# A change to a kernel

A Trainium2 kernel in raw Bass for eight cores. Each change is traced through the code before it is run; then its result is given, and at the end why.

## The inputs

From the reference program:

~~~python
kernel_name = 'mk_seq_postln_d1_jaxref_1024_0634b2'
def setup_inputs(seed: int = 0):
    np.random.seed(seed)
    _w = jnp.asarray
    def _L0_attn_setup():
        import jax, jax.numpy as jnp
        import numpy as np
        B, S, E, H, D = (2, 2048, 1024, 16, 64)
        key = jax.random.key(seed)
        ks = jax.random.split(key, 9)
        sc = 0.02
        return {'x': jax.random.normal(ks[0], (B, S, E), dtype=jnp.float32), 'Wq': jax.random.normal(ks[1], (H, E, D), dtype=jnp.float32) * sc, 'bq': jax.random.normal(ks[2], (H, D), dtype=jnp.float32) * sc, 'Wk': jax.random.normal(ks[3], (H, E, D), dtype=jnp.float32) * sc, 'bk': jax.random.normal(ks[4], (H, D), dtype=jnp.float32) * sc, 'Wv': jax.random.normal(ks[5], (H, E, D), dtype=jnp.float32) * sc, 'bv': jax.random.normal(ks[6], (H, D), dtype=jnp.float32) * sc, 'Wo': jax.random.normal(ks[7], (E, E), dtype=jnp.float32) * sc, 'bo': jax.random.normal(ks[8], (E,), dtype=jnp.float32) * sc}
    _L0_attn_in = _L0_attn_setup()
    def _L0_ffn_setup():
        import jax, jax.numpy as jnp
        import numpy as np
        DIM = 1024
        HIDDEN = 3072
        SCALE = 1.0 / 127.0
        def _dequant(w_int, dtype):
            return w_int.astype(dtype) * jnp.asarray(SCALE, dtype)
        key = jax.random.key(seed)
        k_x, k_g, k_u, k_d = jax.random.split(key, 4)
        x = jax.random.normal(k_x, (4, 2048, DIM), dtype=jnp.float32)
        w_gate = jax.random.randint(k_g, (HIDDEN, DIM), -127, 128, dtype=jnp.int32)
        w_up = jax.random.randint(k_u, (HIDDEN, DIM), -127, 128, dtype=jnp.int32)
        w_down = jax.random.randint(k_d, (DIM, HIDDEN), -127, 128, dtype=jnp.int32)
        return {'x': x, 'w_gate': w_gate, 'w_up': w_up, 'w_down': w_down}
    _L0_ffn_in = _L0_ffn_setup()
    _d = {
        "L0_attn_x": _L0_attn_in["x"],
        "L0_attn_Wq": _L0_attn_in["Wq"],
        "L0_attn_bq": _L0_attn_in["bq"],
        "L0_attn_Wk": _L0_attn_in["Wk"],
        "L0_attn_bk": _L0_attn_in["bk"],
        "L0_attn_Wv": _L0_attn_in["Wv"],
        "L0_attn_bv": _L0_attn_in["bv"],
        "L0_attn_Wo": _L0_attn_in["Wo"],
        "L0_attn_bo": _L0_attn_in["bo"],
        "L0_ffn_w_gate": _L0_ffn_in["w_gate"],
        "L0_ffn_w_up": _L0_ffn_in["w_up"],
        "L0_ffn_w_down": _L0_ffn_in["w_down"],
    }
    _x0 = _d["L0_attn_x"]
    _d["L0_attn_x"] = jax.random.normal(jax.random.fold_in(jax.random.key(seed), 1), (4, 4096, 1024), dtype=_x0.dtype)
    del _x0
    return _d
~~~

## The kernel

This version passes the check below. Parts that the changes do not touch are left out, as marked.

~~~python
# ... lines 1 to 3 stand in the diff
import concourse.bass as bass
import concourse.mybir as mybir
from concourse.bass_utils import run_bass_kernel_spmd
F32 = mybir.dt.float32
BF16 = mybir.dt.bfloat16
I32 = mybir.dt.int32
AF = mybir.ActivationFunctionType
ALU = mybir.AluOpType
SEQ, EMB, NHEAD, DHEAD, HID = 4096, 1024, 16, 64, 3072
NPAIR, NEC, NHC = 8, 8, 24
NQ = 2048
NTC = SEQ // 128
# ... lines 16 to 212 stand in the diff
        return self.unit_no[unit] + 1
def build():
    nc = bass.Bass("TRN2", target_bir_lowering=False)
    es = ExitStack()
    d = {}
    for name, shape, dt in [
        ('x', (8, 128, NEC, 512), F32), ('xq', (NQ, EMB), F32),
        ('wq', (NPAIR, 128, NEC, 128), F32), ('wk', (NPAIR, 128, NEC, 128), F32),
# ... lines 221 to 229 left out
    es.enter_context(nc.sbuf_tensor('arena', [128, 207 * KB], mybir.dt.uint8))
    def place(name, kb, shape, dt):
        return nc.alloc_sbuf_tensor_at(name, list(shape), dt, offset=SBUF0 + int(kb * KB))
    o_allT = place('o_allT', 0, [128, NPAIR, NQ], BF16)
    x1T = place('x1T', 0, [128, NEC, NQ], BF16)
    xT = place('xT', 32, [128, NEC, SEQ], BF16)
    x1 = place('x1', 32, [128, 16, EMB], BF16)
    y2 = place('y2', 64, [128, NY2, EMB], F32)
    wgb = place('wgb', 80, [128, 4, NEC, 128], BF16)
    wub = place('wub', 88, [128, 4, NEC, 128], BF16)
    V2 = place('V2', 96, [128, 2, NTC, 4, 65], BF16)
    wo_sb = place('wo_sb', 96, [128, NPAIR, EMB], BF16)
    hT = place('hT', 96, [128, NHC, 1024], BF16)
    K2T = place('K2T', 129, [128, 2, SEQ], BF16)
    y1 = place('y1', 129, [128, 2, EMB], F32)
    Q2T = place('Q2T', 145, [128, 2, NQ], BF16)
    wd_sb = place('wd_sb', 144, [128, NHC, EMB], BF16)
    wq_sb = place('wq_sb', 153, [128, 2, NEC, 128], BF16)
# ... lines 248 to 256 stand in the diff
    rec = place('rec', 206.5, [128, 2, 2, 2], F32)
    bv_sb = place('bv_sb', 206.65625, [128, NPAIR], F32)
    bq_sb = place('bq_sb', 206.6875, [128, NPAIR], F32)
    bk_sb = place('bk_sb', 206.71875, [128, NPAIR], F32)
    eps_sb = place('eps_sb', 206.75, [128, 1], F32)
    st = place('st', 206.78125, [128, 2, 2, 6], F32)
# ... lines 263 to 279 stand in the diff
    sem_preset = sem('sem_preset')
    sem_x0 = [sem(f'sem_x0{i}') for i in range(4)]
    sem_xin = [None] + [sem(f'sem_xin{i}') for i in range(1, 8)]
    sem_wk = [sem(f'sem_wk{i}') for i in range(2)]
    sem_wq = [sem(f'sem_wq{i}') for i in range(2)]
    sem_wv = [sem(f'sem_wv{i}') for i in range(2)]
    sem_wo = sem('sem_wo')
    sem_wgu = [sem(f'sem_wgu{i}') for i in range(4)]
    sem_wd = sem('sem_wd')
    sem_bo = [sem(f'sem_bo{i}') for i in range(12)]
    sem_xq = [sem(f'sem_xq{i}') for i in range(12)]
    sem_unit = sem('sem_unit')
    sem_ev = sem('sem_ev')
    sem_s = sem('sem_s')
# ... lines 294 to 301 stand in the diff
    sem_rs = sem('sem_rs')
    sem_n = sem('sem_n')
    sem_g = sem('sem_g')
    sem_u = sem('sem_u')
    sem_silu = sem('sem_silu')
    sem_h = sem('sem_h')
    sem_y = [sem(f'sem_y{i}') for i in range(NY2)]
    consts = [('bq', bq_sb), ('bk', bk_sb), ('bv', bv_sb), ('mk', mask_sb), ('ident', ident)]
    with nc.Block() as block:
        @block.sync
        def _(sp):
            for name, dst in consts:
                sp.dma_start(dst[:], d[name]).then_inc(sem_const, 16)
            for qt in range(16):
                if qt < 2:
                    sp.wait_ge(sem_unit, plan.done('V', 3, 15))
                elif qt == 5:
                    sp.wait_ge(sem_unit, plan.done('K', 7, 7))
                    sp.wait_ge(sem_unit, plan.done('Q', 7, 3))
                elif qt >= 12:
                    sp.wait_ge(sem_ev, plan.done('W', xq_slot(qt), 1))
                sp.dma_start(xq_sb[xq_slot(qt)][:], d['bo']).then_inc(sem_bo[xq_slot(qt)], 16)
            for j in range(16):
                sp.wait_ge(sem_n, 16 + j + 1)
                sp.dma_start(y[j * 128:(j + 1) * 128], y2[:, j % NY2]).then_inc(sem_y[j % NY2], 16)
            for i in range(NY2):
# ... lines 328 to 337 stand in the diff
                if g >= 2:
                    pool.wait_ge(sem_unit, plan.done('V', g - 2, 15))
                pool.dma_start(wv_sb[:, g % 2], d['wv'][g]).then_inc(sem_wv[g % 2], 16)
            def load_x(b):
                pool.dma_start(xT[:, :, b * 512:(b + 1) * 512], d['x'][b]).then_inc(sem_xin[b], 16)
            def add_rows(qt):
                slot = xq_slot(qt)
                pool.wait_ge(sem_bo[slot], 16 * (qt // 12 + 1))
                pool.dma_start(xq_sb[slot][:], d['xq'][qt * 128:(qt + 1) * 128],
                               accum_op=ALU.add).then_inc(sem_xq[slot], 16)
            def load_gu(i):
                if i >= 4:
                    pool.wait_ge(sem_u, plan.waves.index((i - 4, 1)) + 1)
                hc = i % NHC
                pool.dma_start(wgb[:, i % 4], d['wg'][hc]).then_inc(sem_wgu[i % 4], 16)
                pool.dma_start(wub[:, i % 4], d['wu'][hc]).then_inc(sem_wgu[i % 4], 16)
            pool.dma_start(wk_sb[:, 0], d['wk'][0]).then_inc(sem_wk[0], 16)
            for i in range(4):
                ecs = slice(2 * i, 2 * i + 2)
                pool.dma_start(xT[:, ecs, 0:512], d['x'][0][:, ecs, :]).then_inc(sem_x0[i], 16)
            load_v(0)
            load_x(1)
            pool.dma_start(wq_sb[:, 0], d['wq'][0]).then_inc(sem_wq[0], 16)
            load_x(2)
            pool.memset(eps_sb[:], EPS).then_inc(sem_preset, 1)
            for a in range(2):
                pool.memset(V2[:, a, :, :, 64:65], 1.0).then_inc(sem_preset, 1)
# ... lines 365 to 369 left out
            load_v(2)
            load_qk(3)
# ... lines 372 to 378 stand in the diff
            pool.wait_ge(sem_unit, plan.done('K', 7, 7))
            pool.wait_ge(sem_unit, plan.done('Q', 7, 3))
            for i in range(4):
                load_gu(i)
            for qt in range(5, 16):
# ... lines 384 to 393 stand in the diff
                load_gu(2 + c)
            for i in range(8, 2 * NHC):
                load_gu(i)
        @block.tensor
        def _(pe):
            def project(unit, ps, first, last):
                kind, a, i = unit
                if kind == 'K':
                    if first == 0:
                        pe.wait_ge(sem_wk[a % 2], 16 * (a // 2 + 1))
                        if a == 0 and i:
                            pe.wait_ge(sem_xin[i], 16)
# ... lines 406 to 420 stand in the diff
                        pe.wait_ge(sem_wv[a % 2], 16 * (a // 2 + 1))
                    for j in range(2 * first, 2 * last):
                        h, ec = j // NEC, j % NEC
                        c = 2 * i + h
                        inst = pe.matmul(ps[:, h * 256:(h + 1) * 256],
                                         xT[:, ec, c * 128:(c + 1) * 128],
                                         wv_sb[:, a % 2, ec, :],
                                         start=(ec == 0), stop=(ec == NEC - 1))
                return inst
            def rows_out(unit, ps, first, last):
# ... lines 431 to 454 stand in the diff
            def down(unit, ps):
                _, qt, half = unit
                if qt == 0 and half == 0:
                    pe.wait_ge(sem_wd, 16 * 6)
                if qt % 4 == 0 and half == 0:
# ... lines 460 to 514 stand in the diff
                    pe.wait_ge(sem_ev, plan.done('T', q1 // 128 + 3))
# ... lines 516 to 539 stand in the diff
                    elif unit[0] == 'Y':
                        inst = down(unit, ps)
                    else:
                        inst = project(unit, ps, first, last)
                    if last == plan.SIZE[unit[0]]:
                        inst.then_inc(sem_unit, 1)
                elif what == 'S':
# ... lines 547 to 552 stand in the diff
        def _(act):
            act.wait_ge(sem_preset, 3)
# ... lines 555 to 563 stand in the diff
                    act.activation(ln_sb[:, no % 2], mv[:, no % 2, 1:2], AF.Ln,
                                   bias=eps_sb[:]).then_inc(sem_ln, 1)
                    act.wait_ge(sem_ln, no + 1)
                    act.activation(rs[:, no % 2], ln_sb[:, no % 2], AF.Exp,
                                   scale=-0.5).then_inc(sem_rs, 1)
                else:
                    act.wait_ge(sem_g, no + 1)
                    if no >= 2:
                        act.wait_ge(sem_h, no - 1)
                    act.activation(gs[:, no % 2], ps_s[no % 2][:, 0, :], AF.Silu,
                                   scale=1.0 / 127.0).then_inc(sem_silu, 1)
        @block.vector
        def _(dve):
# ... lines 577 to 601 stand in the diff
                    dve.wait_ge(sem_bn, 2 * norm + 2)
                    dve.bn_aggr(mv[:, norm % 2, :], st[:, norm % 2]).then_inc(sem_mv, 1)
            def rows_out(unit, ps, no):
                _, qt, half = unit
                cols = slice(half * 512, (half + 1) * 512)
                if half == 0:
# ... lines 608 to 614 stand in the diff
                _, qt, half = unit
# ... lines 616 to 656 stand in the diff
                        src, dst = y1[:, no % 2], x1[:, no]
                    else:
                        src = dst = y2[:, (no - 16) % NY2]
                    dve.tensor_scalar(dst, src, mv[:, no % 2, 0:1], rs[:, no % 2],
                                      ALU.subtract, ALU.mult).then_inc(sem_n, 1)
                else:
                    i, half = plan.waves[no]
                    q0 = half * 512
                    dve.wait_ge(sem_u, no + 1)
                    dve.wait_ge(sem_silu, no + 1)
                    if no == 48:
                        dve.wait_ge(sem_unit, plan.done('Y', 7, 1))
                    dve.tensor_mul(hT[:, hslot(i % NHC), q0:q0 + 512], ps_s[no % 2][:, 1, :],
                                   gs[:, no % 2]).then_inc(sem_h, 1)
    es.close()
    return nc
def _prep_shared(inp):
    bf = ml_dtypes.bfloat16
# ... lines 675 to 713 left out
def _key_order(r):
    own = np.arange(64 * r, 64 * r + 64)
    return np.concatenate([own, (own + 64) % 128])
def _mask(r):
    keys, rows = _key_order(r), np.arange(64 * r, 64 * r + 64)
# ... lines 719 to 741 left out
~~~

## The check

Each version is built for the chip and then run in the instruction-level simulator with its race detector on. The run must end, and the outputs must be finite and agree with the reference within bounds. A version can fail by a data race, a semaphore race, a deadlock, NaN or inf, wrong values, a read of memory that it has not written, or a refusal by the build. The simulator fills memory that was never written with NaN and refuses most reads of bytes that still belong to an earlier tile.

## Change 1, to the kernel above

~~~diff
--- before.py
+++ after.py
@@ -1,3 +1,4 @@
+import itertools
 import numpy as np
 import ml_dtypes
 from contextlib import ExitStack
@@ -16,197 +17,242 @@
 SCALE = 0.125
 FS2 = 1.0 / (127.0 * 127.0)
 EPS = 1e-5
-NSLOT = 8
+NSLOT = 3
+NROWS = 7
 NY2 = 4
 SBUF0 = 16512
 KB = 1024
 class Plan:
-    SIZE = dict(K=8, Q=8, V=8, W=8, Y=24, O=1, T=2)
+    SIZE = dict(K=8, Q=8, q=4, V=8, W=8, Y=24, T=2)
+    SCORES, PRODUCTS, CHANGE, EXP, MASK, EVICT, DIVIDE = 0.5, 0.55, 0.5, 2.1, 1.3, 5, 6
     def __init__(self):
+        self.halves = []
+        self.block_end = []
+        self.masked = {}
+        for p in range(NPAIR):
+            for t in range(8):
+                c = 4 * t
+                own = [[(kc, 0, 256)] for kc in range(c + 2)] + [[(c + 2, 0, 128), (c + 3, 128, 128)]]
+                for i, pieces in enumerate(own):
+                    if i >= c:
+                        self.masked.setdefault(self.tile(len(self.halves), 1), len(self.masked))
+                    self.halves.append((p, t, pieces, i))
+                self.block_end.append(len(self.halves) - 1)
+        n = len(self.halves)
         self.tiles = []
-        self.blocks = []
-        self.block_tiles = []
-        self.block_of = []
+        self.completes = []
+        for h in range(0, n, 6):
+            own = [(k, i) for k in range(h, min(h + 6, n)) for i in range(2)]
+            for m in (h // 3, h // 3 + 1):
+                here = [x for x in own if self.tile(*x) == m]
+                if here:
+                    self.tiles.append(here)
+                    self.completes.append([k for k, i in here if i == 1])
         self.units = []
         self.unit_no = {}
+        self.bank = []
+        self.before = []
+        self.last_in = [None] * 3
         self.pe = []
         self.act = []
         self.dve = []
-        self.next_out = 0
-        self.masked = {}
-        for p in range(NPAIR):
-            for t in range(4):
-                c = 8 * t
-                own = [[(kc, 0, 512)] for kc in range(c + 2)]
-                own += [[(c + 2, 0, 384), (c + 6, 384, 128)], [(c + 3, 0, 384), (c + 7, 384, 128)],
-                        [(c + 4, 0, 256), (c + 5, 256, 256)]]
-                first = len(self.tiles)
-                for i, pieces in enumerate(own):
-                    if i >= c:
-                        self.masked[len(self.tiles)] = len(self.masked)
-                    self.tiles.append((p, t, pieces, i))
-                    self.block_of.append(len(self.blocks))
-                self.blocks.append((p, t))
-                self.block_tiles.append(range(first, len(self.tiles)))
         self.waves = [(i, half) for half in range(2) for i in range(4)]
         self.waves += [(i, half) for i in range(4, 2 * NHC) for half in range(2)]
-        self._first_units()
+        for i, u in enumerate((('K', 0, 0), ('V', 0, 0), ('V', 0, 1), ('q', 0, 0),
+                               ('K', 0, 1), ('q', 0, 1), ('V', 0, 2), ('V', 0, 3))):
+            self._unit(*u, bank=i % 3)
         self._attention()
         self._network()
-    def _first_units(self):
-        for u in (('K', 0, 0), ('V', 0, 0), ('V', 0, 1), ('K', 0, 1), ('Q', 0, 0), ('V', 0, 2), ('V', 0, 3)):
-            self._unit(*u)
     def _attention(self):
         n = len(self.tiles)
         shares = self._shares()
         norms = {}
+        todo = []
+        clock = act = 0
+        exp_end = {}
+        exp_ready = {}
+        bank_free = o_free = 0
         ready = []
         for g in range(0, n, 2):
-            for m in (g, g + 1):
+            here = [m for m in (g, g + 1) if m < n]
+            for m in here:
+                clock = max(clock, exp_end.get(m - 2, 0)) + self.SCORES * len(self.tiles[m]) / 2
+                act = exp_end[m] = max(act, clock) + self.EXP * len(self.tiles[m]) / 2
                 self.pe.append(('S', m))
                 self.act.append(('X', m))
-            self.act.extend(('R', qt) for qt in norms.get(g - 2, ()))
-            for m in (g - 1, g):
+                exp_ready[m] = act + 1
                 if m in self.masked:
-                    self.dve.append(('M', m))
-            self.dve.extend(('N', qt) for qt in norms.get(g - 4, ()))
-            ready += range(max(g - 2, 0), g)
-            starts = [i for i, m in enumerate(ready) if i and self.tiles[m][3] == 0]
-            if starts:
-                for m in ready[:starts[0]]:
-                    self._products(m)
-                ready = ready[starts[0]:]
-            here = shares.get(g, ())
-            for u, first, last in here:
-                if first == 0:
-                    self._new(*u)
-                no = self.unit_no[u]
-                self.pe.append(('U', (no, first, last)))
-                if last == self.SIZE[u[0]]:
-                    self.dve.append(('E', no))
-                    if u[0] == 'W' and u[2] == 1:
-                        norms.setdefault(g, []).append(u[1])
-            if starts and sum(last - first for _, first, last in here) < 6:
-                continue
-            for m in ready:
-                self._products(m)
-            ready = []
-        assert not ready
-        self.dve.append(('M', n - 1))
-        self.late = [qt for g in sorted(norms) for qt in norms[g] if g >= n - 4]
-        self.late_r = [qt for g in sorted(norms) for qt in norms[g] if g >= n - 2]
-    def _products(self, m):
-        self.pe.append(('P', m))
-        own = self.block_tiles[self.block_of[m]]
-        if m >= own[-2]:
-            self.dve.append(('D', (self.block_of[m], m - own[-2])))
+                    todo.append((act, ('M', m)))
+                    exp_ready[m] += self.MASK * sum(len(self.halves[h][2])
+                                                    for h in self.completes[m] if self.diagonal(h))
+            for qt in norms.get(g - 2, ()):
+                self.act.append(('R', qt))
+                todo.append((act + 3, ('N', qt)))
+            clock += self.CHANGE
+            for m in (g - 2, g - 1):
+                if m >= 0:
+                    ready += self.completes[m]
+            queue = list(shares.get(g, ()))
+            while queue or ready:
+                may_u = queue and (queue[0][1] > 0 or clock >= bank_free)
+                p_time = 0
+                if ready:
+                    p_time = exp_ready[self.tile(ready[0], 1)]
+                    if self.halves[ready[0]][3] == 0:
+                        p_time = max(p_time, o_free)
+                may_p = ready and clock >= p_time
+                border = any(self.halves[h][3] == 0 for h in ready[1:])
+                if not may_u and not may_p:
+                    if not queue and self.halves[ready[0]][3] == 0 and g < n - 2:
+                        break
+                    clock = min(([bank_free] if queue else []) + ([p_time] if ready else []))
+                elif may_u and not (may_p and border):
+                    u, first, last = queue.pop(0)
+                    if first == 0:
+                        self._new(*u)
+                    no = self.unit_no[u]
+                    self.pe.append(('U', (no, first, last)))
+                    clock += last - first
+                    if last == self.SIZE[u[0]]:
+                        todo.append((clock, ('E', no)))
+                        bank_free = clock + self.EVICT
+                        if u[0] == 'W' and u[2] == 1:
+                            norms.setdefault(g, []).append(u[1])
+                else:
+                    h = ready.pop(0)
+                    block = self._products(h)
+                    clock += self.PRODUCTS
+                    if block is not None:
+                        todo.append((clock, ('D', block)))
+                        o_free = clock + self.DIVIDE
+            clock += self.CHANGE
+        self.late_p = ready + self.completes[n - 1]
+        self.dve += [what for _, what in sorted(todo, key=lambda x: x[0])]
+        done = {what for what in self.dve if what[0] == 'N'}
+        self.late = [qt for g in sorted(norms) for qt in norms[g] if ('N', qt) not in done]
+    @staticmethod
+    def tile(h, i):
+        return h // 6 * 2 + (h % 6 // 2 * 2 + i) // 3
+    def diagonal(self, h):
+        return self.halves[h][3] >= 4 * self.halves[h][1]
+    def _products(self, h):
+        self.pe.append(('P', h))
+        if h not in self.block_end:
+            return None
+        block = self.block_end.index(h)
+        if block:
+            self.pe.append(('O', block - 1))
+        return block
     def _shares(self):
-        def rows(qts):
-            out = []
-            for qt in qts:
-                out += [('W', qt, 0), ('W', qt, 1)]
-                if qt:
-                    out.append(('T', qt - 1))
-            return out
         out = {}
         for first, last, units in [
-                (0, 2, [('K', 0, 2), ('V', 0, 4)]), (2, 4, [('V', 0, 5), ('K', 0, 3), ('Q', 0, 1)]),
-                (4, 6, [('V', 0, 6), ('V', 0, 7)]),
-                (6, 18, [('K', 0, 4), ('V', 0, 8), ('V', 0, 9), ('K', 0, 5), ('Q', 0, 2), ('V', 0, 10), ('V', 0, 11)]),
-                (18, 38, [('K', 0, 6), ('V', 0, 12), ('V', 0, 13), ('K', 0, 7), ('Q', 0, 3), ('V', 0, 14), ('V', 0, 15)])]:
+                (0, 2, [('K', 0, 2), ('q', 0, 2)]), (2, 4, [('V', 0, 4), ('V', 0, 5)]),
+                (4, 6, [('K', 0, 3), ('q', 0, 3)]), (6, 8, [('V', 0, 6), ('V', 0, 7)]),
+                (8, 20, [('K', 0, 4), ('q', 0, 4), ('V', 0, 8), ('V', 0, 9),
+                         ('K', 0, 5), ('q', 0, 5), ('V', 0, 10), ('V', 0, 11)]),
+                (20, 36, [('K', 0, 6), ('q', 0, 6), ('V', 0, 12), ('V', 0, 13),
+                          ('K', 0, 7), ('q', 0, 7), ('V', 0, 14), ('V', 0, 15)])]:
             self._spread(out, [(0, last, u) for u in units], range(first, last, 2))
+        def step(p, t=0):
+            return (self.block_end[8 * p + t - 1] + 1) // 6 * 2 if p or t else 0
         units = []
         for p in range(1, NPAIR):
-            for t in range(4):
-                for u in (('K', p, 2 * t), ('K', p, 2 * t + 1), ('Q', p, t)):
-                    units.append((68 * (p - 1), self.block_tiles[4 * p + t][0] // 2 * 2, u))
+            for t in range(8):
+                units.append((step(p - 1) + 2, step(p, t), ('K', p, t)))
+                if t % 2 == 0:
+                    units.append((step(p - 1) + 2, step(p, t), ('Q', p, t // 2)))
         for a in range(1, 4):
             for i in range(16):
-                units.append((68 * (2 * a - 2) + 2 if a > 1 else 0,
-                              self.block_tiles[8 * a + i // 4][0] // 2 * 2 + 2, ('V', a, i)))
-        self._spread(out, sorted(units, key=lambda x: x[1]), range(38, 486, 2))
-        self._spread(out, [], range(486, 488, 2))
-        self._spread(out, [(0, 544, u) for u in rows(range(7))], range(488, 544, 2))
-        assert self.next_out == 31
+                units.append((step(2 * a - 2) + 6 if a > 1 else 0, step(2 * a, i // 2) + 2, ('V', a, i)))
+        self._spread(out, sorted(units, key=lambda x: x[1]), range(36, 326, 2))
+        rows = []
+        for qt in range(NROWS):
+            rows += [('W', qt, 0), ('W', qt, 1)]
+            if qt:
+                rows.append(('T', qt - 1))
+        self._spread(out, [(0, len(self.tiles) + 1, u) for u in rows], range(326, len(self.tiles), 2))
         return out
     def _spread(self, out, units, steps):
         left = sum(self.SIZE[x[2][0]] for x in units)
         now, done = None, 0
+        due = 0
         for i, g in enumerate(steps):
             here = out[g] = []
-            room = -(-left // (len(steps) - i))
-            while room > 0 and (now or units):
+            due += left / len(steps)
+            while now or units:
                 if not now:
                     may = [x for x in units if x[0] <= g]
-                    if not may:
+                    if not may or due < 2 and i < len(steps) - 1:
                         break
                     now = may[0]
                     units.remove(now)
                 size = self.SIZE[now[2][0]]
-                share = min(room, size - done) if size >= 8 else size
+                share = size - done if due >= size - done - 2.5 or size < 8 or i == len(steps) - 1 else 4
                 here.append((now[2], done, done + share))
                 done += share
-                left -= share
-                room -= share
+                due -= share
                 if done < size:
                     break
                 assert g < now[1], (g, now)
                 now, done = None, 0
-                if self._out_ready(g):
-                    here.append((('O', self.next_out), 0, 1))
-                    self.next_out += 1
+                if due < 8 and i < len(steps) - 1:
                     break
-            if not here and self._out_ready(g):
-                here.append((('O', self.next_out), 0, 1))
-                self.next_out += 1
         assert not units and not now
-    def _out_ready(self, g):
-        return self.next_out < 31 and (self.block_tiles[self.next_out][-1] + 1) // 2 * 2 + 4 <= g
     def _waves(self, *ws):
         for w in ws:
             self.pe.append(('G', w))
             self.act.append(('G', w))
             self.dve.append(('H', w))
     def _network(self):
-        n = len(self.tiles)
-        self._unit('W', 7, 0)
-        self._products(n - 2)
-        self._products(n - 1)
-        self.act.extend(('R', qt) for qt in self.late_r)
-        self.dve.extend(('N', qt) for qt in self.late)
+        ring = itertools.cycle((0, 2, 1))
+        def unit(*u):
+            self._unit(*u, bank=next(ring))
+        unit('W', NROWS, 0)
+        for h in self.late_p:
+            block = self._products(h)
+            if block is not None:
+                self.dve.append(('D', block))
+        for qt in self.late:
+            if ('R', qt) not in self.act:
+                self.act.append(('R', qt))
+            self.dve.append(('N', qt))
         w = 0
-        for qt in range(7, 16):
-            if qt > 7:
-                self._unit('T', qt - 2)
-                self._unit('W', qt, 0)
+        for qt in range(NROWS, 16):
+            if qt > NROWS:
+                unit('T', qt - 2)
+                unit('W', qt, 0)
                 self.dve.append(('N', qt - 1))
-            self._unit('W', qt, 1)
-            if qt == 8:
-                self._unit('O', 31)
+            unit('W', qt, 1)
+            if qt == NROWS + 1:
+                self.pe.append(('O', len(self.block_end) - 1))
+                self.dve.append(('B', len(self.block_end) - 1))
             self._waves(w)
             self.act.append(('R', qt))
             w += 1
-        self._unit('T', 14)
+        unit('T', 14)
         self.dve.append(('N', 15))
         self._waves(w)
-        self._unit('T', 15)
+        unit('T', 15)
         self._waves(*range(w + 1, 48))
         for half in range(2):
             if half:
                 self._waves(*range(48, 96))
             for qt in range(8 * half, 8 * half + 8):
-                self._unit('Y', qt, 0)
+                unit('Y', qt, 0)
                 if qt % 8:
                     self.dve.append(('N', 16 + qt - 1))
-                self._unit('Y', qt, 1)
+                unit('Y', qt, 1)
                 self.act.append(('R', 16 + qt))
             self.dve.append(('N', 16 + qt))
-    def _new(self, *unit):
-        self.unit_no[unit] = len(self.units)
+    def _new(self, *unit, bank=0):
+        no = self.unit_no[unit] = len(self.units)
         self.units.append(unit)
-        return self.unit_no[unit]
-    def _unit(self, *unit):
-        u = self._new(*unit)
+        self.bank.append(bank)
+        self.before.append(self.last_in[bank])
+        self.last_in[bank] = no
+        return no
+    def _unit(self, *unit, bank=0):
+        u = self._new(*unit, bank=bank)
         self.pe.append(('U', (u, 0, self.SIZE[unit[0]])))
         self.dve.append(('E', u))
     def done(self, *unit):
@@ -248,9 +294,9 @@
     wk_sb = place('wk_sb', 157, [128, 2, NEC, 128], BF16)
     wv_sb = place('wv_sb', 161, [128, 2, NEC, 256], BF16)
     xq_sb = [place(f'xq_sb{i}', kb, [128, EMB], F32)
-             for i, kb in enumerate((161, 165, 185, 194, 200, 64, 68, 72, 76, 60, 56, 52))]
-    PT = place('PT', 169, [128, NSLOT, 2, 512], BF16)
-    o_nat = place('o_nat', 192, [128, 2, 4, 128], BF16)
+             for i, kb in enumerate((161, 165, 187, 194, 200, 64, 68, 72, 76, 60, 56, 52))]
+    PT = place('PT', 169, [128, NSLOT, 6, 512], BF16)
+    o_nat = place('o_nat', 192, [128, 2, 2, 128], BF16)
     gs = place('gs', 198, [128, 2, 512], BF16)
     ident = place('ident_sb', 206, [128, 128], BF16)
     mask_sb = place('mask_sb', 206.25, [128, 128], BF16)
@@ -263,17 +309,20 @@
     mv = place('mv', 206.875, [128, 2, 2], F32)
     ln_sb = place('ln_sb', 206.90625, [128, 2, 1], F32)
     rs = place('rs', 206.9375, [128, 2, 1], F32)
-    ps_s = [es.enter_context(nc.psum_tensor(f'ps_s{i}', [128, 2, 512], F32)) for i in range(2)]
-    ps_u = [es.enter_context(nc.psum_tensor(f'ps_u{i}', [128, 512], F32)) for i in range(2)]
-    ps_o = [es.enter_context(nc.psum_tensor(f'ps_o{i}', [128, 2, 2, 65], F32)) for i in range(2)]
-    def own(ec, qt):
-        return xT[:, ec, qt * 1024:(qt + 1) * 1024].rearrange("p (c k) -> p c k", k=128)[:, :, 0:64]
+    ps_s = [es.enter_context(nc.psum_tensor(f'ps_s{i}', [128, 3, 512], F32)) for i in range(2)]
+    ps_u = es.enter_context(nc.psum_tensor('ps_u', [128, 512], F32))
+    bank_o = es.enter_context(nc.psum_tensor('bank_o', [128, 512], F32))
+    ps_o = bank_o[:, 0:260].rearrange("p (q h f) -> p q h f", q=2, h=2)
+    ps_t = bank_o[:, 260:388].bitcast(BF16)
+    unit_banks = [ps_u[:], ps_s[0][:, 2, :], ps_s[1][:, 2, :]]
+    def own(ec, q0, n):
+        return xT[:, ec, 2 * q0:2 * (q0 + n)].rearrange("p (c k) -> p c k", k=128)[:, :, 0:64]
     def hslot(hc):
         return (hc + 8) % NHC
     def xq_slot(qt):
         return qt if qt < 12 else qt - 9
     plan = Plan()
-    ntile = len(plan.tiles)
+    ntile, nhalf, nblock = len(plan.tiles), len(plan.halves), len(plan.block_end)
     def sem(name):
         return es.enter_context(nc.semaphore(name))
     sem_const = sem('sem_const')
@@ -294,8 +343,10 @@
     sem_exp = sem('sem_exp')
     sem_mask = sem('sem_mask')
     sem_pv = sem('sem_pv')
-    sem_rec = [sem(f'sem_rec{i}') for i in range(2)]
-    sem_o = [sem(f'sem_o{i}') for i in range(2)]
+    sem_rec = sem('sem_rec')
+    sem_o = sem('sem_o')
+    sem_tr = sem('sem_tr')
+    sem_ot = sem('sem_ot')
     sem_bn = sem('sem_bn')
     sem_mv = sem('sem_mv')
     sem_ln = sem('sem_ln')
@@ -328,10 +379,12 @@
                 sp.wait_ge(sem_y[i], 16 * (16 // NY2))
         @block.gpsimd
         def _(pool):
+            def last_q(p):
+                return ('Q', p, 3) if p else ('q', 0, 7)
             def load_qk(p):
                 if p >= 2:
                     pool.wait_ge(sem_unit, plan.done('K', p - 2, 7))
-                    pool.wait_ge(sem_unit, plan.done('Q', p - 2, 3))
+                    pool.wait_ge(sem_unit, plan.done(*last_q(p - 2)))
                 pool.dma_start(wk_sb[:, p % 2], d['wk'][p]).then_inc(sem_wk[p % 2], 16)
                 pool.dma_start(wq_sb[:, p % 2], d['wq'][p]).then_inc(sem_wq[p % 2], 16)
             def load_v(g):
@@ -372,7 +425,7 @@
             load_v(3)
             for p in range(4, NPAIR):
                 load_qk(p)
-            pool.wait_ge(sem_pv, plan.block_tiles[4 * 5 + 3][-1] + 1)
+            pool.wait_ge(sem_pv, plan.block_end[8 * 5 + 7] + 1)
             pool.dma_start(wo_sb[:], d['wo']).then_inc(sem_wo, 16)
             for qt in range(5):
                 add_rows(qt)
@@ -384,10 +437,10 @@
                 add_rows(qt)
             def load_wd(c):
                 pool.dma_start(wd_sb[:, 4 * c:4 * c + 4], d['wd'][:, 4 * c:4 * c + 4]).then_inc(sem_wd, 16)
-            pool.wait_ge(sem_pv, ntile)
+            pool.wait_ge(sem_pv, nhalf)
             for c in range(3):
                 load_wd(c)
-            pool.wait_ge(sem_unit, plan.done('O', 31))
+            pool.wait_ge(sem_tr, nblock)
             load_gu(4)
             for c in range(3, 6):
                 load_wd(c)
@@ -406,15 +459,16 @@
                     for ec in range(first, last):
                         if a == 0 and i == 0 and ec % 2 == 0:
                             pe.wait_ge(sem_x0[ec // 2], 16)
-                        inst = pe.matmul(ps[:], wk_sb[:, a % 2, ec, :],
+                        inst = pe.matmul(ps, wk_sb[:, a % 2, ec, :],
                                          xT[:, ec, i * 512:(i + 1) * 512],
                                          start=(ec == 0), stop=(ec == NEC - 1))
-                elif kind == 'Q':
+                elif kind in 'Qq':
                     if first == 0:
                         pe.wait_ge(sem_wq[a % 2], 16 * (a // 2 + 1))
-                    for ec in range(first, last):
-                        inst = pe.matmul(ps[:].rearrange("p (c k) -> p c k", k=64),
-                                         wq_sb[:, a % 2, ec, :], own(ec, i),
+                    n = 512 if kind == 'Q' else 256
+                    for ec in range(NEC * first // plan.SIZE[kind], NEC * last // plan.SIZE[kind]):
+                        inst = pe.matmul(ps[:, 0:n].rearrange("p (c k) -> p c k", k=64),
+                                         wq_sb[:, a % 2, ec, :], own(ec, n * i, n),
                                          start=(ec == 0), stop=(ec == NEC - 1))
                 else:
                     if first == 0:
@@ -431,24 +485,22 @@
                 _, qt, half = unit
                 if first == 0:
                     pe.wait_ge(sem_wo, 16)
-                    pe.wait_ge(sem_ev, plan.done('O', 4 * 7 + qt // 4))
+                    pe.wait_ge(sem_ot, 8 * 7 + qt // 2 + 1)
                 for hdc in range(first, last):
-                    inst = pe.matmul(ps[:], o_allT[:, hdc, qt * 128:(qt + 1) * 128],
+                    inst = pe.matmul(ps, o_allT[:, hdc, qt * 128:(qt + 1) * 128],
                                      wo_sb[:, hdc, half * 512:(half + 1) * 512],
                                      start=(hdc == 0), stop=(hdc == NPAIR - 1))
                 return inst
-            def block_out(b, ps):
+            def block_out(b):
                 if b == 0:
                     pe.wait_ge(sem_const, 16 * len(consts))
+                pe.wait_ge(sem_o, b + 1)
                 for i in range(2):
-                    pe.wait_ge(sem_o[i], b + 1)
-                out = ps[:].bitcast(BF16)
-                for i in range(4):
-                    inst = pe.transpose(out[:, i * 128:(i + 1) * 128], o_nat[:, b % 2, i, :], ident[:])
-                return inst
+                    inst = pe.transpose(ps_t[:, i * 128:(i + 1) * 128], o_nat[:, b % 2, i, :], ident[:])
+                inst.then_inc(sem_tr, 1)
             def transposed(qt, ps):
                 pe.wait_ge(sem_n, qt + 1)
-                out = ps[:].bitcast(BF16).rearrange("p (e k) -> p e k", k=128)
+                out = ps.bitcast(BF16).rearrange("p (e k) -> p e k", k=128)
                 for ec in range(NEC):
                     inst = pe.transpose(out[:, ec, :], x1[:, qt, ec * 128:(ec + 1) * 128], ident[:])
                 return inst
@@ -460,55 +512,63 @@
                     last = ((qt // 8 + 1) * NHC - 1, qt % 8 // 4)
                     pe.wait_ge(sem_h, plan.waves.index(last) + 1)
                 for hc in range(NHC):
-                    inst = pe.matmul(ps[:], hT[:, hslot(hc), (qt % 8) * 128:(qt % 8 + 1) * 128],
+                    inst = pe.matmul(ps, hT[:, hslot(hc), (qt % 8) * 128:(qt % 8 + 1) * 128],
                                      wd_sb[:, hc, half * 512:(half + 1) * 512],
                                      start=(hc == 0), stop=(hc == NHC - 1))
                 return inst
-            def scores(g):
-                p, t, pieces, place = plan.tiles[g]
-                if place == 0:
-                    pe.wait_ge(sem_ev, plan.done('K', p, 2 * t + 1))
-                    pe.wait_ge(sem_ev, plan.done('Q', p, t))
-                if g >= 2:
-                    pe.wait_ge(sem_exp, g - 1)
-                for kc, c0, n in pieces:
-                    for h in range(2):
-                        r = slice(64 * h, 64 * h + 64)
-                        inst = pe.matmul(ps_s[g % 2][:, h, c0:c0 + n],
+            def scores(m):
+                if m >= 2:
+                    pe.wait_ge(sem_exp, m - 1)
+                else:
+                    for no, bank in enumerate(plan.bank[:8]):
+                        if bank == m + 1:
+                            pe.wait_ge(sem_ev, no + 1)
+                for h, i in plan.tiles[m]:
+                    p, t, pieces, place = plan.halves[h]
+                    if place == 0 and i == 0:
+                        pe.wait_ge(sem_ev, plan.done('K', p, t))
+                        if p == 0:
+                            pe.wait_ge(sem_ev, plan.done('q', p, t))
+                        elif t % 2 == 0:
+                            pe.wait_ge(sem_ev, plan.done('Q', p, t // 2))
+                    r = slice(64 * i, 64 * i + 64)
+                    bank = (h % 6 // 2 * 2 + i) % 3
+                    for kc, c0, n in pieces:
+                        c = h % 2 * 256 + c0
+                        inst = pe.matmul(ps_s[m % 2][:, bank, c:c + n],
                                          K2T[r, p % 2, kc * 128:(kc + 1) * 128],
-                                         Q2T[r, p % 2, (t + 1) * 512 - n:(t + 1) * 512],
-                                         start=True, stop=True, tile_position=(64 * h, 0))
+                                         Q2T[r, p % 2, (t + 1) * 256 - n:(t + 1) * 256],
+                                         start=True, stop=True, tile_position=(64 * i, 0))
                 inst.then_inc(sem_s, 1)
-            def products(g):
-                p, t, pieces, place = plan.tiles[g]
-                b = plan.block_of[g]
-                if g == 0:
+            def products(h):
+                p, t, pieces, place = plan.halves[h]
+                m, slot, bank = plan.tile(h, 1), h // 6 % NSLOT, h % 6 // 2 * 2
+                if h == 0:
                     pe.wait_ge(sem_preset, 3)
                 if place == 0:
-                    pe.wait_ge(sem_ev, plan.done('V', p // 2, 4 * t + 3))
-                    if b:
-                        for i in range(2):
-                            pe.wait_ge(sem_o[i], b)
-                if g in plan.masked:
-                    pe.wait_ge(sem_mask, plan.masked[g] + 1)
+                    pe.wait_ge(sem_ev, plan.done('V', p // 2, 2 * t + 1))
+                    if p or t:
+                        pe.wait_ge(sem_o, 8 * p + t)
+                if plan.diagonal(h):
+                    pe.wait_ge(sem_mask, plan.masked[m] + 1)
                 else:
-                    pe.wait_ge(sem_exp, g + 1)
+                    pe.wait_ge(sem_exp, m + 1)
                 for kc, c0, n in pieces:
                     for i in range(n // 128):
-                        qt = 4 - n // 128 + i
-                        for h in range(2):
-                            inst = pe.matmul(ps_o[qt // 2][:, qt % 2, h, :],
-                                             PT[:, g % NSLOT, h, c0 + 128 * i:c0 + 128 * i + 128],
-                                             V2[:, (p // 2) % 2, kc, 2 * (p % 2) + h, :],
-                                             start=(kc == 0 and qt % 2 == 0 and h == 0),
-                                             stop=(kc == 8 * t + 2 * qt + 1), skip_group_check=True)
+                        qt = 2 - n // 128 + i
+                        c = h % 2 * 256 + c0 + 128 * i
+                        for k in range(2):
+                            inst = pe.matmul(ps_o[:, qt, k, :], PT[:, slot, bank + k, c:c + 128],
+                                             V2[:, (p // 2) % 2, kc, 2 * (p % 2) + k, :],
+                                             start=(kc == 0 and qt == 0 and k == 0),
+                                             stop=(kc == 4 * t + 2 * qt + 1), skip_group_check=True)
                 inst.then_inc(sem_pv, 1)
             def wave(w):
                 i, half = plan.waves[w]
-                bank, hc = ps_s[w % 2], i % NHC
+                hc = i % NHC
                 q1 = (i // NHC) * 1024 + half * 512
                 if w < 2:
-                    pe.wait_ge(sem_exp, ntile - 1 + w)
+                    pe.wait_ge(sem_exp, ntile)
                 if half == 0:
                     pe.wait_ge(sem_wgu[i % 4], 32 * (i // 4 + 1))
                 if hc == 0:
@@ -516,24 +576,24 @@
                 if w >= 2:
                     pe.wait_ge(sem_silu, w - 1)
                 for ec in range(NEC):
-                    inst = pe.matmul(bank[:, 0, :], wgb[:, i % 4, ec, :], x1T[:, ec, q1:q1 + 512],
+                    inst = pe.matmul(ps_s[w % 2][:, 0, :], wgb[:, i % 4, ec, :], x1T[:, ec, q1:q1 + 512],
                                      start=(ec == 0), stop=(ec == NEC - 1))
                 inst.then_inc(sem_g, 1)
                 if w >= 2:
                     pe.wait_ge(sem_h, w - 1)
                 for ec in range(NEC):
-                    inst = pe.matmul(bank[:, 1, :], wub[:, i % 4, ec, :], x1T[:, ec, q1:q1 + 512],
+                    inst = pe.matmul(ps_s[w % 2][:, 1, :], wub[:, i % 4, ec, :], x1T[:, ec, q1:q1 + 512],
                                      start=(ec == 0), stop=(ec == NEC - 1))
                 inst.then_inc(sem_u, 1)
             for what, no in plan.pe:
                 if what == 'U':
                     no, first, last = no
-                    unit, ps = plan.units[no], ps_u[no % 2]
-                    if first == 0 and no >= 2:
-                        pe.wait_ge(sem_ev, no - 1)
-                    if unit[0] == 'O':
-                        inst = block_out(unit[1], ps)
-                    elif unit[0] == 'W':
+                    unit, ps = plan.units[no], unit_banks[plan.bank[no]]
+                    if first == 0 and plan.before[no] is not None:
+                        pe.wait_ge(sem_ev, plan.before[no] + 1)
+                    if first == 0 and plan.bank[no] and no >= 8:
+                        pe.wait_ge(sem_exp, ntile)
+                    if unit[0] == 'W':
                         inst = rows_out(unit, ps, first, last)
                     elif unit[0] == 'T':
                         inst = transposed(unit[1], ps)
@@ -547,6 +607,8 @@
                     scores(no)
                 elif what == 'P':
                     products(no)
+                elif what == 'O':
+                    block_out(no)
                 else:
                     wave(no)
         @block.scalar
@@ -555,9 +617,10 @@
             for what, no in plan.act:
                 if what == 'X':
                     act.wait_ge(sem_s, no + 1)
-                    if no >= NSLOT:
-                        act.wait_ge(sem_pv, no - NSLOT + 1)
-                    act.activation(PT[:, no % NSLOT], ps_s[no % 2][:], AF.Exp,
+                    if no >= 2 * NSLOT:
+                        act.wait_ge(sem_pv, plan.tiles[no - 2 * NSLOT][-1][0] + 1)
+                    n, k = len(plan.tiles[no]) // 2, no % 2 * 3
+                    act.activation(PT[:, no // 2 % NSLOT, k:k + n, :], ps_s[no % 2][:, 0:n, :], AF.Exp,
                                    scale=SCALE).then_inc(sem_exp, 1)
                 elif what == 'R':
                     act.wait_ge(sem_mv, no + 1)
@@ -577,25 +640,32 @@
             def project(unit, ps):
                 kind, a, i = unit
                 if kind == 'K':
-                    dve.tensor_scalar(K2T[:, a % 2, i * 512:(i + 1) * 512], ps[:],
+                    dve.tensor_scalar(K2T[:, a % 2, i * 512:(i + 1) * 512], ps,
                                       bk_sb[:, a:a + 1], None, ALU.add).then_inc(sem_ev, 1)
-                elif kind == 'Q':
-                    dve.tensor_scalar(Q2T[:, a % 2, i * 512:(i + 1) * 512], ps[:],
+                elif kind in 'Qq':
+                    n = 512 if kind == 'Q' else 256
+                    dve.tensor_scalar(Q2T[:, a % 2, i * n:(i + 1) * n], ps[:, 0:n],
                                       bq_sb[:, a:a + 1], None, ALU.add).then_inc(sem_ev, 1)
                 else:
                     dve.tensor_copy(V2[:, a % 2, 2 * i:2 * i + 2, :, 0:64],
-                                    ps[:].rearrange("p (c h f) -> p c h f", c=2, f=64)
+                                    ps.rearrange("p (c h f) -> p c h f", c=2, f=64)
                                     ).then_inc(sem_ev, 1)
-            def normalised(b, i):
-                own = plan.block_tiles[b]
-                dve.wait_ge(sem_pv, own[-2 + i] + 1)
-                dve.reciprocal(rec[:, i], ps_o[i][:, :, :, 64]).then_inc(sem_rec[i], 1)
-                if b >= 2:
-                    dve.wait_ge(sem_unit, plan.done('O', b - 2))
-                dve.wait_ge(sem_rec[i], b + 1)
-                dve.tensor_mul(o_nat[:, b % 2, 2 * i:2 * i + 2, :].rearrange("p q (h f) -> p q h f", f=64),
-                               ps_o[i][:, :, :, 0:64],
-                               rec[:, i].unsqueeze(3).broadcast_to([128, 2, 2, 64])).then_inc(sem_o[i], 1)
+            def rows_in(b):
+                dve.wait_ge(sem_tr, b + 1)
+                p, t = b // 8, b % 8
+                dve.tensor_scalar(o_allT[:, p, t * 256:(t + 1) * 256], ps_t, bv_sb[:, p:p + 1], None,
+                                  ALU.add).then_inc(sem_ot, 1)
+            def normalised(b):
+                if b:
+                    dve.wait_ge(sem_tr, b)
+                dve.wait_ge(sem_pv, plan.block_end[b] + 1)
+                dve.reciprocal(rec[:, b % 2], ps_o[:, :, :, 64]).then_inc(sem_rec, 1)
+                if b:
+                    rows_in(b - 1)
+                dve.wait_ge(sem_rec, b + 1)
+                dve.tensor_mul(o_nat[:, b % 2].rearrange("p q (h f) -> p q h f", f=64),
+                               ps_o[:, :, :, 0:64],
+                               rec[:, b % 2].unsqueeze(3).broadcast_to([128, 2, 2, 64])).then_inc(sem_o, 1)
             def statistics(row, half, norm):
                 dve.bn_stats(st[:, norm % 2, half, :], row).then_inc(sem_bn, 1)
                 if half == 1:
@@ -608,7 +678,7 @@
                     dve.wait_ge(sem_xq[xq_slot(qt)], 16 * (qt // 12 + 1))
                     if qt >= 2:
                         dve.wait_ge(sem_n, qt - 1)
-                dve.tensor_add(y1[:, qt % 2, cols], ps[:], xq_sb[xq_slot(qt)][:, cols]).then_inc(sem_ev, 1)
+                dve.tensor_add(y1[:, qt % 2, cols], ps, xq_sb[xq_slot(qt)][:, cols]).then_inc(sem_ev, 1)
                 dve.wait_ge(sem_ev, no + 1)
                 statistics(y1[:, qt % 2, cols], half, qt)
             def down(unit, ps, no):
@@ -616,41 +686,42 @@
                 cols = slice(half * 512, (half + 1) * 512)
                 if half == 0 and qt >= NY2:
                     dve.wait_ge(sem_y[qt % NY2], 16 * (qt // NY2))
-                dve.scalar_tensor_tensor(y2[:, qt % NY2, cols], ps[:], FS2, x1[:, qt, cols],
+                dve.scalar_tensor_tensor(y2[:, qt % NY2, cols], ps, FS2, x1[:, qt, cols],
                                          ALU.mult, ALU.add).then_inc(sem_ev, 1)
                 dve.wait_ge(sem_ev, no + 1)
                 statistics(y2[:, qt % NY2, cols], half, 16 + qt)
             dve.wait_ge(sem_const, 16 * len(consts))
             for what, no in plan.dve:
                 if what == 'E':
-                    unit, ps = plan.units[no], ps_u[no % 2]
+                    unit, ps = plan.units[no], unit_banks[plan.bank[no]]
                     dve.wait_ge(sem_unit, no + 1)
                     if unit[0] == 'W':
                         rows_out(unit, ps, no)
                     elif unit[0] == 'T':
                         qt = unit[1]
                         dve.tensor_copy(x1T[:, :, qt * 128:(qt + 1) * 128],
-                                        ps[:].bitcast(BF16).rearrange("p (e k) -> p e k", k=128)
+                                        ps.bitcast(BF16).rearrange("p (e k) -> p e k", k=128)
                                         ).then_inc(sem_ev, 1)
-                    elif unit[0] == 'O':
-                        p, t = plan.blocks[unit[1]]
-                        dve.tensor_scalar(o_allT[:, p, t * 512:(t + 1) * 512],
-                                          ps[:].bitcast(BF16)[:, 0:512], bv_sb[:, p:p + 1], None,
-                                          ALU.add).then_inc(sem_ev, 1)
                     elif unit[0] == 'Y':
                         down(unit, ps, no)
                     else:
                         project(unit, ps)
                 elif what == 'M':
                     dve.wait_ge(sem_exp, no + 1)
-                    for kc, c0, n in plan.tiles[no][2]:
-                        k = 64 + 64 * (kc % 2)
-                        part = PT[:, no % NSLOT, :, c0:c0 + k]
-                        inst = dve.tensor_mul(part, part,
-                                              mask_sb[:, 128 - k:128].unsqueeze(1).broadcast_to([128, 2, k]))
+                    for h in plan.completes[no]:
+                        if not plan.diagonal(h):
+                            continue
+                        for kc, c0, n in plan.halves[h][2]:
+                            k = 64 + 64 * (kc % 2)
+                            c, bank = h % 2 * 256 + c0, h % 6 // 2 * 2
+                            part = PT[:, h // 6 % NSLOT, bank:bank + 2, c:c + k]
+                            inst = dve.tensor_mul(part, part,
+                                                  mask_sb[:, 128 - k:128].unsqueeze(1).broadcast_to([128, 2, k]))
                     inst.then_inc(sem_mask, 1)
                 elif what == 'D':
-                    normalised(*no)
+                    normalised(no)
+                elif what == 'B':
+                    rows_in(no)
                 elif what == 'N':
                     dve.wait_ge(sem_rs, no + 1)
                     if no < 16:
~~~

### Trace

1. Hunks in order.
- `Plan`: blocks of 256 queries, "halves" of 256 columns, tiles of three banks, a clock model that orders `pe`, `act`, `dve`; units carry a bank number.
- SBUF: `PT` [128,3,6,512] at 169 KiB, `xq_sb2` to 187, `o_nat` halved.
- PSUM: `ps_s` 2×3 banks, `ps_u`, `bank_o` holding `ps_o` and `ps_t`.
- Semaphores: one `sem_rec`, one `sem_o`; new `sem_tr`, `sem_ot`.
- Pool waits renumbered.
- PE: `q` units, `block_out`, `scores`, `products`, `wave`, unit banks.
- ACT: Exp over `n` banks.
- DVE: `rows_in`, `normalised`, mask loop.

2. Space. PSUM takes 3+3+1+1 = 8 banks. `PT` is 18432 bytes, 169 to 187 KiB; `xq_sb2` covers 187 to 191, below `o_nat` at 192. `ps_t` is fp32 columns 260:388, 256 bf16, starting at byte 1040, word aligned.

3. Counts. Block t has 4t+3 halves; a pair has 112+24 = 136; the total is 1088 = 181·6+2. That gives 362 tiles plus tile 362 with halves 1086 and 1087, so `ntile` = 363 and the last Exp has `n` = 2. `tile(h,i)` sends (0,·),(1,·),(2,0),(3,0) to the even tile and (2,1),(3,1),(4,·),(5,·) to the odd one. The `PT` index `k`+bank equals `h % 6 // 2 * 2 + i`, the index that `products` reads. At g = 362 `ready` takes tiles 360 and 361, and `late_p` adds `completes[362]`; every half is multiplied.

4. Build asserts. `_spread` asserts `g < now[1]`. The middle call holds 56 K, 28 Q and 48 V units, 1056 in size over 145 steps, about 7.3 a step. `step(1,0)` = 136//6·2 = 44, so K(1,0) and Q(1,0) must end before 44: steps 36 and 38 do it. V(1,·) is due from `step(2,0)`+2 = 92. Before 90 lie K(1,·), Q(1,·), K(2,0), Q(2,0): 112 of about 197 available. Pairs 2 and 3 together need 192+128 = 320 over 45 steps, about 330, on top of that lead. Pair 7's units are due up to `step(7,7)` = 352, past the end at 326. These totals meet the deadlines; the single steps were not all run.

5. Do two row tiles write one bank together? The Trainium skill, "PSUM — Partial Sum Buffer", says TensorE writes from different row tiles into one bank collide without synchronisation. Within an even tile bank 0 takes i=0, bank 1 i=1, bank 2 i=0; within an odd tile banks 0, 1, 2 take i=1, 0, 1. One row tile per bank per tile, and reuse sits behind `pe.wait_ge(sem_exp, m - 1)`.

6. PE writes into `bank_o` against DVE reads. The PE order is last products of b, O(b−1), first products of b+1. `block_out(b-1)` waits `sem_o >= b`, the multiply of b−1. `normalised(b)` waits `sem_tr >= b` and `sem_pv` before its first read, so both PE writers are complete. The first products of b+1 wait `sem_o >= 8*p+t` = b+1, raised by the multiply of b.

Does that cover the `ps_t` read in `rows_in(b-1)`? It raises `sem_ot`, which the next `block_out` does not wait on. It stands before the multiply on the DVE queue, which the same page calls strict FIFO, and it is a read by the engine whose later instruction raises `sem_o`. The PE's next access to the bank follows that increment. This order rests on the queue and not on a direct wait, so it remains a risk.

7. Written-bits in `bank_o`. A transpose clears the bank's bits. It is issued after the last products of b, and matmuls complete in program order. Block b+1 opens with `start=(kc == 0 and qt == 0 and k == 0)`, which clears bits and not data; the other three groups overwrite disjoint columns. The data of `ps_t` was read in `normalised(b)` before then. For the last block 63: O(62) follows the products, D(63) reads, O(63) waits `sem_o >= 64`, and `B` waits `sem_tr >= 64`.

8. `o_nat` and `rec`. The multiply of b overwrites `o_nat[:, b % 2]`, last read by O(b−2); `sem_tr >= b` covers it, replacing the removed `plan.done('O', b - 2)` wait. `rec[:, b%2]` is rewritten after the multiply of b−2: `sem_tr >= b` implies O(b−1), which waited `sem_o >= b`.

9. Unit banks. The first eight units use banks 0,1,2,0,1,2,0,1; `scores(0)` waits for evictions 1, 4, 7 and `scores(1)` for 2, 5. Later units on banks 1 and 2 wait `sem_exp >= ntile`; waves use indices 0 and 1 only. W(7,0) takes bank 0. `sem_ev` counts stay in unit order because E entries sort by a rising clock.

10. `PT` reuse. X(no) waits for the products of `tiles[no-6][-1][0]`: half 3 of the group for an even tile, half 5 for an odd one, the last readers of indices 0:3 and 3:6. Those products follow their masks. Is that product issued on PE before PE needs X(no)? Products lag by one step, or two after the `break`; PE needs X(no) at S(no+2). The lag is inside the six tiles, so no cycle forms.

11. Mask numbering. `masked` fills in ascending tile order and M entries sort by rising `act`, so `sem_mask` counts match. Each masked tile completes a diagonal half, which defines `inst`. The last half packs (c+2 at column 0) and (c+3 at column 128), both for query tile 1; `stop` at kc = 4t+1 and 4t+3 agrees.

12. Can the sorted DVE list deadlock? M(m) has time `exp_end[m]`; P of a masked half is issued at clock ≥ `act+1`, so D and E entries after it sort later. M(m) needs only S(m) and earlier ACT work. An E or D sorted before M(m) but issued after S(m) depends on PE work that does not need M(m). N(qt) has time act+3 after R(qt), whose statistics come from an E of step g−2, with an earlier time. T(qt−1) follows W(qt,1), 16 clock units after W(qt−1,1); N(qt−1) is timed about a step later plus 3, and steps here last about 10. E(T) sorted before N would hang; the margin looks positive but thin. W(qt,0) waits `sem_ot >= 57+qt//2`, raised in D(57+qt//2). Block 57 ends at half 961, near tile 321, before 326; block 60 ends at 1006, near tile 335, while W(6,0) comes near 355.

13. `K2T` and `Q2T` overwrite. K(p,·) starts from `step(p-1)+2`, after every score of pair p−2 in PE order, and the eviction waits on `sem_unit`. V(a) from `step(2a-2)+6` follows the lagging products. In `_network`, `late` is normally empty, since N entries join `todo`; a W(6,1) ending at the last steps goes through `late`.

14. Weighing. No fault is certain. The riskiest new access is the shared `bank_o`, closed by `dve.wait_ge(sem_tr, b)` and `pe.wait_ge(sem_o, 8 * p + t)`. The open risks are the `ps_t` read ordered only by the DVE queue, the T/N order, and the asserts. The forecast is a pass.

Verdict before the run: it passes the check (chance of passing: 62 in 100).

### Result

The version passed the check.

## Why change 1 passed

A near version failed with a data race:

~~~text
PsumBankConflict: PSUM bank conflict (core 0): PE WRITE(ps_s0) and the earlier PE WRITE(ps_s0) both use PSUM bank 1, partitions 0-31, and nothing orders them: the earlier instruction is PE instruction #98 and engine PE is only synchronized with PE instructions through #96. PSUM collision: two Tensor Engine matmuls from different row tiles (stationary operands at SBUF partitions 64 and 0, tiling mode 64x128) write the same PSUM bank quadrant (partitions 0-127 and 0-127) without ordering. The PE array runs different row tiles of one tiling mode concurrently; on trn2 this is NRT error 1004 (PSUM_COLLISION) at 4 or more fp32 columns per matmul and silently wrong sums at 1-2 columns.
[cut]
~~~

From that version to this one (the hunks that bear on the fault; 14 others are left out):

~~~diff
--- before.py
+++ after.py
@@ -36,9 +36,17 @@
                 for i, pieces in enumerate(own):
                     if i >= c:
-                        self.masked.setdefault(len(self.halves) // 3, len(self.masked))
+                        self.masked.setdefault(self.tile(len(self.halves), 1), len(self.masked))
                     self.halves.append((p, t, pieces, i))
                 self.block_end.append(len(self.halves) - 1)
         n = len(self.halves)
-        self.tiles = [range(h, min(h + 3, n)) for h in range(0, n, 3)]
+        self.tiles = []
+        self.completes = []
+        for h in range(0, n, 6):
+            own = [(k, i) for k in range(h, min(h + 6, n)) for i in range(2)]
+            for m in (h // 3, h // 3 + 1):
+                here = [x for x in own if self.tile(*x) == m]
+                if here:
+                    self.tiles.append(here)
+                    self.completes.append([k for k, i in here if i == 1])
         self.units = []
         self.unit_no = {}
@@ -90,5 +98,5 @@
                 p_time = 0
                 if ready:
-                    p_time = exp_ready[ready[0] // 3]
+                    p_time = exp_ready[self.tile(ready[0], 1)]
                     if self.halves[ready[0]][3] == 0:
                         p_time = max(p_time, o_free)
@@ -285,5 +296,5 @@
     xq_sb = [place(f'xq_sb{i}', kb, [128, EMB], F32)
              for i, kb in enumerate((161, 165, 187, 194, 200, 64, 68, 72, 76, 60, 56, 52))]
-    PT = place('PT', 169, [128, NSLOT, 2, 768], BF16)
+    PT = place('PT', 169, [128, NSLOT, 6, 512], BF16)
     o_nat = place('o_nat', 192, [128, 2, 2, 128], BF16)
     gs = place('gs', 198, [128, 2, 512], BF16)
@@ -515,7 +524,7 @@
                         if bank == m + 1:
                             pe.wait_ge(sem_ev, no + 1)
-                for j, h in enumerate(plan.tiles[m]):
+                for h, i in plan.tiles[m]:
                     p, t, pieces, place = plan.halves[h]
-                    if place == 0:
+                    if place == 0 and i == 0:
                         pe.wait_ge(sem_ev, plan.done('K', p, t))
                         if p == 0:
@@ -523,15 +532,16 @@
                         elif t % 2 == 0:
                             pe.wait_ge(sem_ev, plan.done('Q', p, t // 2))
+                    r = slice(64 * i, 64 * i + 64)
+                    bank = (h % 6 // 2 * 2 + i) % 3
                     for kc, c0, n in pieces:
-                        for i in range(2):
-                            r = slice(64 * i, 64 * i + 64)
-                            inst = pe.matmul(ps_s[m % 2][:, i, 256 * j + c0:256 * j + c0 + n],
-                                             K2T[r, p % 2, kc * 128:(kc + 1) * 128],
-                                             Q2T[r, p % 2, (t + 1) * 256 - n:(t + 1) * 256],
-                                             start=True, stop=True, tile_position=(64 * i, 0))
+                        c = h % 2 * 256 + c0
+                        inst = pe.matmul(ps_s[m % 2][:, bank, c:c + n],
+                                         K2T[r, p % 2, kc * 128:(kc + 1) * 128],
+                                         Q2T[r, p % 2, (t + 1) * 256 - n:(t + 1) * 256],
+                                         start=True, stop=True, tile_position=(64 * i, 0))
                 inst.then_inc(sem_s, 1)
             def products(h):
                 p, t, pieces, place = plan.halves[h]
-                m, j = h // 3, h % 3
+                m, slot, bank = plan.tile(h, 1), h // 6 % NSLOT, h % 6 // 2 * 2
                 if h == 0:
                     pe.wait_ge(sem_preset, 3)
~~~

The place most open to a break is the score write in `scores`, where the two heads run as separate row tiles, `tile_position=(64 * i, 0)`, with no wait between them. The Trainium skill, "PSUM — Partial Sum Buffer", says TensorE writes from different row tiles into one bank collide unless software orders them. The message applies the same rule.

The near version's declaration of `ps_s` is not printed. Its index `ps_s[m % 2][:, i, 256 * j + c0:256 * j + c0 + n]`, with `j` up to 2, and the bank in the message fit `[128, 2, 768]`. Head 0 covered flat columns 0:768 and head 1 covered 768:1536, so columns 512:1024 of `ps_s0` held both heads. The third half of head 0 wrote 512:768 and the first half of head 1 wrote 768:1024. The message names bank 1 of `ps_s0` and stationary operands at partitions 64 and 0. It gives PE instruction #98 as the earlier write. Only `scores` uses the 64-row tiles that the message names, and in bank 1 only these two halves bring both heads together, so the pair is those two score matmuls.

This version uses `[128, 3, 512]` with `bank = (h % 6 // 2 * 2 + i) % 3`. An even tile sends heads 0, 1, 0 to banks 0, 1, 2, and an odd tile sends heads 1, 0, 1. A `ps_s` buffer always serves tiles of one parity, so among the score writes each bank keeps one row tile throughout. The original kernel gave each head its own bank through `ps_s[g % 2][:, h, c0:c0 + n]` on `[128, 2, 512]`.

The trace in hindsight. The forecast was right, and step 5 decided it.

Step 4's "about 197 available" stands: steps 36 to 88 number 27, and 27·1056/145 gives about 197. Step 12 is false at "T(qt−1) follows W(qt,1), 16 clock units after W(qt−1,1)": from qt = 2, T(qt−2) lies between them, so the units sum to 18, plus scores and products.

Step 4 rested on totals. Step 12's "steps here last about 10" is too low: the plan's constants give about 14 (3 for scores, 3.3 for products, 1 for changes, about 6.5 for units). Its "near 355" was an estimate; `_spread` puts W(6,0) at step 360. Its "needs only S(m) and earlier ACT work" leaves out the `sem_pv` wait of X(m), which step 10 treats. Step 13 is false at "`late` is normally empty": `_spread` puts W(6,1) in the last step, 362, so `late` holds row tile 6.

The pass settles the `_spread` asserts, the T/N order and, for the detector, the queue-ordered `ps_t` read. The chip was not run.

To carry over. When a PSUM tensor written by matmuls from different row tiles is reshaped, map each write to its 512-column fp32 bank. Check that no bank quadrant takes two row tiles of one tiling mode without a wait or an explicit drain between them; a row of 768 columns straddles a bank.
